# A change to a kernel

A Trainium2 kernel in raw Bass. Each change is traced through the code before it is run; then its result is given, and at the end why.

## The kernel

This version passes the check below. Parts that the changes do not touch are left out, as marked.

~~~python
import concourse.bass as bass
from concourse import mybir
from contextlib import ExitStack
P = 128
def gnn_two_layers(nc, x, src, dst, w_l_t, b_l, w_r_t, w_self_t, b_self, w_neigh_t, b_neigh, gamma, beta, out):
    f32, f16, bf16, i32 = mybir.dt.float32, mybir.dt.float16, mybir.dt.bfloat16, mybir.dt.int32
    ALU, ACT, AX = mybir.AluOpType, mybir.ActivationFunctionType, mybir.AxisListType
    ds = bass.ds
    N, D = x.shape
    E = src.shape[0]
    T = -(-N // P)
    LAST = N - (T - 1) * P
    KC = D // P
    U = 16
    H = U // 2
    EC = -(-(-(-E // P)) // U) * U
    EFULL, EREST = E // EC, E - E // EC * EC
    GROUP = (2, 2)
    GROUPS = [-(-(-(-E // (P * g)) + T - 1) * g // U) * U // g for g in GROUP]
    assert all((E + T * (P * g - 1)) // (P * g) <= n for n, g in zip(GROUPS, GROUP))
    CHUNKS = [n * g for n, g in zip(GROUPS, GROUP)]
    WIN = P * GROUP[0]
    NWIN = -(-E // WIN)
    WB = 4
    WP = NWIN // WB
    WREST = E - (NWIN - 1) * WIN
    assert WB * WP == NWIN and GROUPS[0] <= 512 and NWIN + T - 1 <= GROUPS[0]
    CW = max(CHUNKS)
    EPS = 1e-5
    GB = 8
    SB = 8
    PB = 4
    TW = 2 * D + 4
    XS = 14
    HS = 10
    assert D ** 0.5 * 2 ** HS < 65504
    BATCH = 7
    NOWHERE = 8191
# ... lines 39 to 41 left out
    with ctx:
        def sb(name, shape, dt):
            return ctx.enter_context(nc.sbuf_tensor(name, shape, dt))
        def sem(name):
            return ctx.enter_context(nc.semaphore(name))
        tri = sb("tri", [P, P], f32)
        ones = sb("ones", [P, P], f32)
        ident = sb("ident", [P, P], f32)
# ... lines 50 to 55 left out
        flat = sb("flat", [P, 6 * EC], f32)
# ... lines 57 to 85 left out
        MB = PB
        RB = (3, 2)
        ACT_CLEARS = 4
        RANKING = CHUNKS[0] // U - EC // U
        RIDE = U // GROUP[0]
        AHEAD = T - RANKING * RIDE
        assert 1 <= AHEAD <= MB
        HC = EC // 2
        MARK = 2.0 ** 18
# ... lines 95 to 110 left out
        HB = 4
        apart = sb("apart", [P, 2 * HB, P], f16)
        row_unit = sb("row_unit", [P, 1], f32)
        PAIR = [0, 1, 2, 0, 1, 2, 0, 1]
        G1 = GROUP[1]
        assert len(PAIR) * G1 == U and CHUNKS[1] % (2 * U) == 0
        def pair_before(q):
            return next(d for d in range(1, len(PAIR) + 1) if PAIR[(q - d) % len(PAIR)] == PAIR[q])
# ... lines 119 to 131 left out
        w_a = sb("w_a", [P, KC, D], f32)
        w_b = sb("w_b", [P, KC, D], f32)
        pick = [w[0:T, :, :].rearrange("p k n -> p (k n)").bitcast(f16).rearrange("p (b m) -> p b m", m=P) for w in (w_a, w_b)]
        PICK = 2 * KC * D // P
        vec = [where[:, :, :].bitcast(f32).rearrange("p a c -> p (a c)")[:, k * D:(k + 1) * D] for k in range(3)]
        vec += [edges[:, :, :].bitcast(f32).rearrange("p a c -> p (a c)")[:, k * D:(k + 1) * D] for k in range(2)]
        OB = 4
        plain = rows[:, :, :].rearrange("p b w -> p (b w)")
        own = plain[:, 0:2 * OB * D].bitcast(f32).rearrange("p (b d) -> p b d", b=OB)
# ... lines 141 to 143 left out
        mean_nb = flat[:, 0:2 * D].rearrange("p (b d) -> p b d", b=2)
        t_nb = flat[:, 2 * D:4 * D].rearrange("p (b d) -> p b d", b=2)
        t_own = flat[:, 4 * D:6 * D].rearrange("p (b d) -> p b d", b=2)
# ... lines 147 to 164 left out
        ps = ctx.enter_context(nc.psum_tensor("ps", [P, 8, 512], f32))
        tables = [nc.dram_tensor(f"table{l}", [T * P, TW], f16, kind="Internal").ap() for l in range(2)]
        h_dram = nc.dram_tensor("h_scratch", [T * P, D], f32, kind="Internal").ap()
        u_dram = nc.dram_tensor("u_scratch", [T * P, D], f32, kind="Internal").ap()
        hb_dram = nc.dram_tensor("hb_scratch", [T * P, D], f32, kind="Internal").ap()
# ... lines 170 to 177 left out
        s_w = sem("s_w")
# ... lines 179 to 195 left out
        lists = {0: {}, 1: {}}
# ... lines 197 to 210 left out
        s_tr = sem("s_tr")
        s_tc = sem("s_tc")
        s_proj = sem("s_proj")
        s_var = sem("s_var")
# ... lines 215 to 249 left out
        XG = 12
        def chunk0(layer):
            return layer * CHUNKS[0]
        def group0(layer):
            return layer * GROUPS[0]
        def slot_tiles(slots, k):
            return (T - 1 - k) // slots + 1
        def stored(layer, t, k):
            n = (t - k) // 2 + 1
            return 32 * n if layer == 0 else 32 * slot_tiles(2, k) + 16 * n
        def loaded(layer, t, k):
            return 16 * (layer * slot_tiles(OB, k) + (t - k) // OB + 1)
        def over_tiles(eng, body):
            for t in range(OB):
                body(t, t)
            with eng.Fori(1, T // OB - 1) as i:
                for k in range(OB):
                    body(OB * i + k, k)
            for t in range(T // OB * OB - OB, T):
                body(t, t % OB)
        def mod2(t, k):
            return k % 2
        FULL16 = EFULL // 16 * 16
        @block.sync
        def _(sp):
# ... lines 275 to 284 left out
                                     "(p j) -> p j", j=WIN)).then_inc(s_wins, 16)
                sp.dma_start(win_i[a][WP - 1:WP, WB - 1, 0:WREST],
                             given[(NWIN - 1) * WIN:E].rearrange("(p j) -> p j", p=1)).then_inc(s_wins, 16)
            for k in range(4):
                sp.dma_start(acc[:, k * XG:(k + 1) * XG, 0:D],
                             x[k * XG * P:(k + 1) * XG * P, :].rearrange("(t p) d -> p t d", p=P)).then_inc(s_x[k], 16)
            sp.dma_start(acc[0:LAST, T - 1, 0:D], x[(T - 1) * P:N, :]).then_inc(s_x[4], 16)
            with sp.Fori(0, T // BATCH) as i:
                for k in range(BATCH):
                    sp.wait_ge(s_high, BATCH * i + k + 1)
                    sp.wait_ge(s_low, BATCH * i + k + 1)
                    sp.wait_ge(s_tail, BATCH * i + k + 1)
                    sp.dma_start(tables[0][ds((BATCH * i + k) * P, P), :], rows[:, k, :]).then_inc(s_tab[k], 16)
            for layer in range(2):
                wa, wb = ((w_l_t, w_r_t), (w_neigh_t, w_self_t))[layer]
                if layer:
                    sp.wait_ge(s_proj, T)
                else:
                    sp.wait_ge(lists[1]["placed"], EC)
                    for n, a in enumerate((b_l, b_self, b_neigh, gamma, beta)):
                        sp.dma_start(vec[n], a.rearrange("(o d) -> o d", o=1).to_broadcast([P, D])).then_inc(s_vec, 16)
                sp.dma_start(w_a[:], wa.rearrange("(k p) n -> p k n", p=P)).then_inc(s_w, 16)
                sp.dma_start(w_b[:], wb.rearrange("(k p) n -> p k n", p=P)).then_inc(s_w, 16)
                source = (x, h_dram)[layer]
                target = (h_dram, out)[layer]
                def load(t, k, n=P):
                    sp.dma_start(own[0:n, k, :], source[ds(t * P, n), :] if not isinstance(t, int)
                                 else source[t * P:t * P + n, :]).then_inc(s_own[k], 16)
                    if layer == 1:
                        sp.dma_start(u_in[k], u_dram[ds(t * P, P), :] if not isinstance(t, int)
                                     else u_dram[t * P:t * P + P, :]).then_inc(s_uin[k], 16)
                        sp.dma_start(hb[:, k, :], hb_dram[ds(t * P, P), :] if not isinstance(t, int)
                                     else hb_dram[t * P:t * P + P, :]).then_inc(s_hbin[k], 16)
                def tile(t, k):
                    rows_of = (lambda a: a[t * P:t * P + n, :]) if isinstance(t, int) else (lambda a: a[ds(t * P, n), :])
                    if layer == 0:
                        n = P
                        sp.wait_ge(s_res, t + 1)
                        sp.dma_start(rows_of(target), res[:, k % 2, :]).then_inc(s_st[k % 2], 16)
                        sp.dma_start(rows_of(tables[1]), res_tab[:, k % 2, :]).then_inc(s_st[k % 2], 16)
                    else:
                        n = LAST if isinstance(t, int) and t == T - 1 else P
                        if not isinstance(t, int) or t + OB < T:
                            sp.wait_ge(s_y, t + 1)
                            load(t + OB, k)
                        sp.wait_ge(s_out, t + 1)
                        sp.dma_start(rows_of(target), res[0:n, k % 2, :]).then_inc(s_st[k % 2], 16)
                        return
                    if not isinstance(t, int) or t + OB < T:
                        last = isinstance(t, int) and t + OB == T - 1
                        load(t + OB, k, LAST if last else P)
                if layer == 1:
                    for k in range(2):
                        sp.wait_ge(s_st[k], stored(0, T - 1 - (T - 1 - k) % 2, k))
                    def side(t):
                        sp.dma_start(hin, h_dram[t * P:t * P + P, :] if isinstance(t, int)
                                     else h_dram[ds(t * P, P), :]).then_inc(s_lin, 16)
                    def side_store(t):
                        sp.wait_ge(s_lev, t + 1)
                        sp.dma_start(u_dram[t * P:t * P + P, :] if isinstance(t, int)
                                     else u_dram[ds(t * P, P), :], uout).then_inc(s_lst, 16)
                    def beta_store(t):
                        sp.wait_ge(s_lhb, t + 1)
                        sp.dma_start(hb_dram[t * P:t * P + P, :] if isinstance(t, int)
                                     else hb_dram[ds(t * P, P), :], hbout).then_inc(s_hst, 16)
                    side(0)
                    beta_store(0)
# ... lines 352 to 370 left out
        def _(pool):
# ... lines 372 to 377 left out
            nc.gpsimd.memset(tri[:], 1.0).then_inc(s_sel, 1)
            nc.gpsimd.memset(ident[:], 0.0).then_inc(s_sel, 1)
            nc.gpsimd.memset(ones[:], 1.0).then_inc(s_const, 1)
            nc.gpsimd.memset(zeros[:], 0.0)
# ... lines 382 to 384 left out
            nc.gpsimd.affine_select(out=tri[:], in_=tri[:], compare_op=ALU.is_gt, fill=0.0, base=0,
                                    pattern=[[1, P]], channel_multiplier=-1).then_inc(s_const, 1)
            nc.gpsimd.affine_select(out=ident[:], in_=ident[:], compare_op=ALU.not_equal, fill=1.0, base=0,
                                    pattern=[[1, P]], channel_multiplier=-1).then_inc(s_const, 1)
            pool.wait_ge(s_scale, 1)
# ... lines 390 to 393 left out
            def tails(i, first=False):
                for k in range(BATCH):
                    if not first:
                        pool.wait_ge(s_tab[k], 16 * i)
                    nc.gpsimd.tensor_copy(rows[:, k, 2 * D:2 * D + 4].bitcast(i32),
                                          tail[:, ds(BATCH * i + k, 1), :].rearrange("p o c -> p (o c)").bitcast(i32)).then_inc(s_tail, 1)
            tails(0, first=True)
            with pool.Fori(1, T // BATCH) as i:
                tails(i)
            for layer in range(2):
# ... lines 404 to 407 left out
                    def clear(t, k):
                        pool.wait_ge(s_mean, t + 1)
                        nc.gpsimd.tensor_copy(acc[:, ds(t, 1), :].rearrange("p o d -> p (o d)"),
                                              zeros[:]).then_inc(s_zero, 1)
# ... lines 412 to 414 left out
                def gathers(i, first=False):
                    for k in range(U):
                        if k % H == 0:
                            pool.wait_ge(s_idx, (layer * CHUNKS[0]) // H + 2 * i + k // H + 1)
                        if not (first and k < GB):
# ... lines 420 to 422 left out
                            pool.wait_ge(s_sel, 2)
                            pool.wait_ge(s_mm, used)
                        nc.gpsimd.indirect_dma_start(
                            out=rows[:, k % GB, :], out_offset=None, in_=tables[layer][:, :],
                            in_offset=bass.IndirectOffsetOnAxis(ap=idx_ring[:, k:k + 1], axis=0),
                        ).then_inc(s_row[k % GB], 16)
                def far_gathers(i, first=False):
                    for k in range(2 * U):
# ... lines 431 to 433 left out
                        if not (first and k < U):
# ... lines 435 to 437 left out
                            pool.wait_ge(s_sel, 2)
                            pool.wait_ge(s_mm, used)
                        nc.gpsimd.indirect_dma_start(
                            out=rows1[k % U], out_offset=None, in_=tables[1][:, :],
# ... lines 442 to 453 left out
            def biases(t, k):
                bias = bias_of[k % 2]
                if not (isinstance(t, int) and t < 2):
                    pool.wait_ge(s_ub, t - 1)
                nc.gpsimd.tensor_scalar(bias, vec[2], has[:, ds(t, 1)], None, ALU.mult).then_inc(s_bb, 1)
                pool.wait_ge(s_bb, t + 1)
                pool.wait_ge(s_uin[k], 16 * ((t - k) // OB + 1))
                nc.gpsimd.tensor_tensor(u_in[k], u_in[k], bias, ALU.add).then_inc(s_ub, 1)
# ... lines 462 to 464 left out
        def _(dve):
            V = nc.vector
            steps = [0]
            chain = [v]
            def link(ins):
                steps[0] += 1
                ins.then_inc(chain[0], 1)
                dve.wait_ge(chain[0], steps[0])
            def loop(n, per, body, start=0):
                begun = steps[0]
                with dve.Fori(start, n) as i:
                    steps[0] = begun + (i - start) * per
                    body(i)
                steps[0] = begun + (n - start) * per
# ... lines 479 to 487 left out
            dve.wait_ge(s_const, 4)
            V.scalar_tensor_tensor(tri_mark[:], ident[:], MARK, tri[:], ALU.mult, ALU.add).then_inc(s_mark, 1)
            dve.wait_ge(s_edges, 16 * 9)
            link(V.tensor_tensor(pos[:, 0:EC], edges[:, 1, :], dst_next, ALU.is_gt))
# ... lines 492 to 512 left out
            def maxima(k0, k1):
                for k in range(k0, k1):
                    tiles = slice(k * XG, min((k + 1) * XG, T))
                    dve.wait_ge(s_x[k], 16)
                    link(V.tensor_reduce(top[:, tiles], acc[:, tiles, 0:D], AX.X, ALU.max, apply_absolute_value=True))
# ... lines 518 to 527 left out
            def make_mask(s, n, b):
                if n >= MB:
                    dve.wait_ge(s["used"], n - MB + 1)
                V.tensor_scalar(mask[n % MB], binf[:], iota_bin[:, b:b + 1], None, ALU.is_equal).then_inc(s["mask"], 1)
            def bin_starts(layer):
                key, other, s = edges[:, 1 - layer, :], edges[:, layer, :], lists[layer]
                g = GROUP[layer]
                link(V.tensor_scalar(inta, key, 7, None, ALU.arith_shift_right))
# ... lines 536 to 543 left out
                for b in range(MB, T):
                    make_mask(s, b, b)
                dve.wait_ge(s["used"], T)
                halves = "p (h c) -> p h c"
                link(V.tensor_copy(count_of.rearrange(halves, h=2), ps[0:T, 6:8, 0:HC]))
# ... lines 549 to 571 left out
            def bin_rank(layer, b):
                s = lists[layer]
                halves = "p (h c) -> p h c"
                dve.wait_ge(s["used"], T + b + 1)
                if b:
                    dve.wait_ge(s["max"], b)
                at = 2 * (b % RB[layer])
                V.tensor_tensor(pos.rearrange(halves, h=2), pos.rearrange(halves, h=2), ps[:, at:at + 2, 0:HC],
                                ALU.max).then_inc(s["max"], 1)
                if b + MB < T:
                    make_mask(s, T + b + MB, b + MB)
            def places(layer):
                dve.wait_ge(lists[layer]["max"], T)
                link(V.tensor_scalar(inta, pos, -MARK, None, ALU.add))
                link(V.tensor_scalar(intb, inta, 7, None, ALU.arith_shift_right))
                link(V.tensor_copy(hi, intb))
                link(V.tensor_scalar(intb, inta, 127, None, ALU.bitwise_and))
                link(V.tensor_copy(lo, intb))
            def unpack(layer):
                s, n = lists[layer], CHUNKS[layer]
                dve.wait_ge(s["placed"], EC)
                halves = "p (h c) -> p h c"
                v2i, v2h = (flat[:, k * 1024:k * 1024 + n].bitcast(i32) for k in (0, 1))
                link(V.tensor_copy(v2i.rearrange(halves, h=2), ps[:, 2:4, 0:n // 2]))
                link(V.tensor_scalar(v2h, v2i, 8, None, ALU.arith_shift_right))
                link(V.scalar_tensor_tensor(g_idx[layer][:].rearrange(halves, h=2), ps[:, 0:2, 0:n // 2], 8.0,
                                            v2h.rearrange(halves, h=2), ALU.mult, ALU.add))
                link(V.tensor_scalar(v2h, v2i, 255, None, ALU.bitwise_and))
                link(V.tensor_scalar(g_loc[layer][:], v2h, -1.0, None, ALU.add))
            dve.wait_ge(s_flag, 3)
            flag = dve.value_load(unsorted[0:1, 0:1], min_val=0, max_val=1)
            with dve.If(flag > 0):
                outer, steps[0], chain[0] = steps[0], 0, v_gen
                bin_starts(0)
                for b in range(T):
                    bin_rank(0, b)
                places(0)
                def bin_column(c, k, first=False):
                    s = lists[0]
                    col = PB * c + k
                    if not first:
                        dve.wait_ge(s["placed"], col - PB + 1)
                    V.tensor_scalar(put1[:, k, :], iota_node[:], lo[:, ds(col, 1)], val1[:, ds(col, 1)],
                                    ALU.is_equal, ALU.mult)
                    V.tensor_scalar(put2[:, k, :], iota_node[:], lo[:, ds(col, 1)], val2[:, ds(col, 1)],
                                    ALU.is_equal, ALU.mult)
                    V.tensor_scalar(where[:, k, 0:CHUNKS[0]], iota_chunk[:, 0:CHUNKS[0]], hi[:, ds(col, 1)], None,
                                    ALU.is_equal).then_inc(s["where"], 1)
                for k in range(PB):
                    bin_column(0, k, first=True)
                with dve.Fori(1, EC // PB) as c:
                    for k in range(PB):
                        bin_column(c, k)
                unpack(0)
                steps[0], chain[0] = outer, v
            bin_starts(1)
            dve.wait_ge(s_bound, T - 2 * XG)
            link(V.tensor_scalar(top[:], top[:], 2.0 ** -60, None, ALU.max))
            link(V.tensor_scalar(top[:].bitcast(i32), top[:].bitcast(i32), 0x7F800000, None, ALU.bitwise_and))
            link(V.tensor_scalar(scale[:], top[:], 2.0 ** -XS, None, ALU.mult))
            V.reciprocal(inv[:], scale[:]).then_inc(s_scale, 1)
            dve.wait_ge(s_scale, 1)
            def hand_over(layer, i, half):
                V.tensor_copy(loc_ring[:, half * H:half * H + H], g_loc[layer][:, ds(i * U + half * H, H)])
                V.tensor_copy(idx_ring[:, half * H:half * H + H],
                              g_idx[layer][:, ds(i * U + half * H, H)]).then_inc(s_idx, 1)
            def low(t):
                k = t % BATCH
                dve.wait_ge(s_high, t + 1)
                V.scalar_tensor_tensor(rows[:, k, D:2 * D], acc[:, t, 0:D], inv[:, t:t + 1], rows[:, k, 0:D], ALU.mult,
                                       ALU.subtract).then_inc(s_low, 1)
# ... lines 643 to 649 left out
            def hot(layer, i, k, first):
                n = chunk0(layer) + U * i + k
                dve.wait_ge(s_row[k % GB], 16 * (chunk0(layer) // GB + (U // GB) * i + k // GB + 1))
                assert SB == GB
                V.tensor_scalar(onehot[:, k % SB, :], iota_node[:], loc_ring[:, k:k + 1],
                                rows[:, k % GB, 2 * D:2 * D + 2].bitcast(f32), ALU.is_equal, ALU.mult).then_inc(s_hot, 1)
            def add(layer, i, q, first=False):
                g = GROUP[layer]
                done = group0(layer) + U // g * i + q
                tile = dve.value_load(g_tile[layer][0:1, ds(U // g * i + q, 1)], min_val=0, max_val=T - 1)
                if not (first and q == 0):
                    dve.wait_ge(s_acc, done)
                dve.wait_ge(s_mm, chunk0(layer) + U * i + g * (q + 1))
                part = ps[:, 4 + 2 * (q % 2):6 + 2 * (q % 2), :].rearrange("p b c -> p (b c)")[:, 0:D + 1]
                tile_acc = acc[:, ds(tile, 1), :].rearrange("p o d -> p (o d)")
                V.tensor_tensor(tile_acc, tile_acc, part, ALU.add).then_inc(s_acc, 1)
            def spots(i, k, first):
                s, col = lists[1], U * i + k
                if k == 0:
                    if not first:
# ... lines 670 to 685 left out
            def evict(t):
                dve.wait_ge(s_lproj, t + 1)
                if not (isinstance(t, int) and t == 0):
                    dve.wait_ge(s_lst, 16 * t)
                V.tensor_tensor(uout, ps[:, 1, :], vec[1], ALU.add).then_inc(s_lev, 1)
            def add_beta(t):
                dve.wait_ge(s_lin, 16 * (t + 1))
                if not (isinstance(t, int) and t == 0):
                    dve.wait_ge(s_hst, 16 * t)
                V.tensor_tensor(hbout, hin, vec[4], ALU.add).then_inc(s_lhb, 1)
            def chunks(layer, i, first=False, last=False, place=None, rank=False):
                g = GROUP[layer]
                for k in range(U):
                    if k % H == 0 and not (first and layer == 0 and k == 0):
                        dve.wait_ge(s_hot, chunk0(layer) + U * i + k)
                    if k == 0:
                        hand_over(layer, i, 1)
                        dve.wait_ge(s_idx, (layer * CHUNKS[0]) // H + 2 * i + 1)
                    if k == H and not last:
                        hand_over(layer, i + 1, 0)
                        dve.wait_ge(s_idx, (layer * CHUNKS[0]) // H + 2 * i + 2)
                    if place is not None:
                        spots(place, k, isinstance(place, int) and place == 0)
                    hot(layer, i, k, first and layer == 0)
                    if rank and k % g == g - 1:
                        bin_rank(1, AHEAD + RIDE * i + k // g)
                    if k % g == 0 and k // g >= 2:
                        add(layer, i, k // g - 2, first and layer == 0)
                    elif k % g == 0 and not first:
                        add(layer, i - 1, U // g - 2 + k // g)
                if last:
                    add(layer, i, U // g - 2)
                    add(layer, i, U // g - 1)
            def hand_batch(j, slot):
                V.tensor_scalar(loc_ring[:, slot * H:slot * H + H], g_loc[1][:, ds(j * H, H)], -1.0, None, ALU.mult)
                V.tensor_copy(idx_ring[:, slot * H:slot * H + H], g_idx[1][:, ds(j * H, H)]).then_inc(s_idx, 1)
            def add_group(i, q):
                n = 2 * len(PAIR) * i + q
                tile = dve.value_load(g_tile[1][0:1, ds(n, 1)], min_val=0, max_val=T - 1)
                dve.wait_ge(s_acc, group0(1) + n)
                dve.wait_ge(s_mm, chunk0(1) + G1 * (n + 1))
                pair = PAIR[q % len(PAIR)]
                part = ps[:, 2 + 2 * pair:4 + 2 * pair, :].rearrange("p b c -> p (b c)")[:, 0:D + 1]
                tile_acc = acc[:, ds(tile, 1), :].rearrange("p o d -> p (o d)")
                V.tensor_tensor(tile_acc, tile_acc, part, ALU.add).then_inc(s_acc, 1)
            def adds(i, last=False, side=(None, None), beside=(None, None)):
                for q in range(2 * len(PAIR)):
                    b = G1 * q // H
                    if G1 * q % H == 0 and not (last and b >= 2):
                        hand_batch(2 * U // H * i + b + 2, (b + 2) % 4)
                    if q % len(PAIR) == 2 and beside[q // len(PAIR)] is not None:
                        add_beta(beside[q // len(PAIR)])
                    if q % len(PAIR) == len(PAIR) - 1 and side[q // len(PAIR)] is not None:
                        evict(side[q // len(PAIR)])
                    add_group(i, q)
            for layer in range(2):
                iters = CHUNKS[layer] // U
                if layer == 0:
                    dve.wait_ge(s_zero, 7)
                    for i in range(RANKING):
                        chunks(0, i, first=(i == 0), rank=True)
                    places(1)
                    chunks(0, RANKING, place=0)
                    with dve.Fori(1, EC // U - 1) as c:
                        chunks(0, c + RANKING, place=c)
                    chunks(0, iters - 1, last=True, place=EC // U - 1)
                    unpack(1)
                else:
                    dve.wait_ge(s_hot, CHUNKS[0])
                    dve.wait_ge(s_mm, CHUNKS[0])
                    for j in range(2):
                        hand_batch(j, j)
                    dve.wait_ge(s_zero, 7 + T)
                    adds(0, side=(None, 0), beside=(0, 1))
                    with dve.Fori(1, T // 2) as i:
                        adds(i, side=(2 * i - 1, 2 * i), beside=(2 * i, 2 * i + 1))
                    adds(T // 2, side=(T - 2, T - 1), beside=(T - 1, None))
                    with dve.Fori(T // 2 + 1, iters // 2 - 1) as i:
                        adds(i)
                    adds(iters // 2 - 1, last=True)
                dve.wait_ge(s_acc, group0(layer) + GROUPS[layer])
                link(V.tensor_scalar(rdeg[:], acc[:, :, D], 1.0, None, ALU.max))
                link(V.tensor_scalar(has[:], acc[:, :, D], 1.0, None, ALU.min))
                V.reciprocal(rdeg[:], rdeg[:]).then_inc(s_deg, 1)
                if layer == 0:
                    dve.wait_ge(s_vec, 16 * 5)
                    for k in range(2):
                        V.memset(res_tab[:, k, 2 * D:2 * D + 2].bitcast(f32), 2.0 ** -HS)
                        V.memset(res_tab[:, k, 2 * D + 2:2 * D + 4].bitcast(bf16), 2.0 ** HS)
                if layer == 1:
                    break
                begun, per = steps[0], 6
                def tile(t, k):
                    steps[0] = begun + t * per
                    part, slot = ps[:, 4 + 2 * (k % 2), :], k % 2
                    dve.wait_ge(s_proj, t + 1)
                    link(V.scalar_tensor_tensor(r, vec[0], has[:, ds(t, 1)], part, ALU.mult, ALU.add))
                    link(V.tensor_tensor(r, r, own[:, k, :], ALU.add))
                    V.bn_stats(st[:], r).then_inc(v, 1)
                    steps[0] += 1
                    now = steps[0] if isinstance(steps[0], int) else dve.to_reg(steps[0])
                    dve.wait_ge(s_edges, 16 * 9)
                    dve.wait_ge(v, now)
                    V.bn_aggr(mv[:], st[:]).then_inc(s_var, 1)
                    dve.wait_ge(s_var, t + 1)
                    dve.wait_ge(s_sd, t + 1)
                    link(V.reciprocal(rs[:], sd[:]))
                    if not (isinstance(t, int) and t < 2):
                        dve.wait_ge(s_st[slot], stored(0, t - 2, slot))
                    link(V.tensor_scalar(res[:, slot, :], r, mv[:, 0:1], rs[:, 0:1], ALU.subtract, ALU.mult))
                    link(V.tensor_scalar(res_tab[:, slot, 0:D], res[:, slot, :], 2.0 ** HS, None, ALU.mult))
                    V.scalar_tensor_tensor(res_tab[:, slot, D:2 * D], res[:, slot, :], 2.0 ** HS,
                                           res_tab[:, slot, 0:D], ALU.mult, ALU.subtract).then_inc(s_res, 1)
                    if isinstance(t, int):
                        assert steps[0] == begun + (t + 1) * per, (steps[0], begun, t)
                over_tiles(dve, tile)
            def since(count, t, n):
                if not (isinstance(t, int) and t < n):
                    dve.wait_ge(count, t - n + 1)
            def relus(t, k):
                x1, col = rr[k % 2], slice(k, k + 1)
                dve.wait_ge(s_pp, t + 1)
                dve.wait_ge(s_ub, t + 1)
                since(s_sqa, t, 2)
                since(s_y1, t, 2)
                V.scalar_tensor_tensor(x1, ps[:, 4 + k, :], rdeg[:, ds(t, 1)], u_in[k], ALU.mult, ALU.add).then_inc(s_ev, 1)
                dve.wait_ge(s_ev, t + 1)
                dve.wait_ge(s_own[k], loaded(1, t, k))
                V.scalar_tensor_tensor(x1, x1, 0.0, own[:, k, :], ALU.max, ALU.add, accum_out=sum_a[:, col]).then_inc(s_sum, 1)
                dve.wait_ge(s_sum, t + 1)
                V.tensor_scalar(nm_a[:, col], sum_a[:, col], -1.0 / D, None, ALU.mult).then_inc(s_na, 1)
            def centre(t, k):
                col = slice(k, k + 1)
                dve.wait_ge(s_na, t + 1)
                since(s_out, t, OB)
                V.scalar_tensor_tensor(yy[k], rr[k % 2], nm_a[:, col], vec[3], ALU.add, ALU.mult).then_inc(s_y1, 1)
                dve.wait_ge(s_da, t + 1)
                V.reciprocal(rs_a[:, col], sd_a[:, col]).then_inc(s_ra, 1)
            def outer_sums(t, k):
                col = slice(k, k + 1)
                dve.wait_ge(s_y1, t + 1)
                dve.wait_ge(s_ra, t + 1)
                dve.wait_ge(s_hbin[k], loaded(0, t, k))
                V.scalar_tensor_tensor(yy[k], yy[k], rs_a[:, col], hb[:, k, :], ALU.mult, ALU.add,
                                       accum_out=sum_b[:, col]).then_inc(s_y, 1)
                dve.wait_ge(s_y, t + 1)
                V.tensor_scalar(nm_b[:, col], sum_b[:, col], -1.0 / D, None, ALU.mult).then_inc(s_nm, 1)
            def factors(t, k):
                col = slice(k, k + 1)
                dve.wait_ge(s_db, t + 1)
                V.reciprocal(rs_b[:, col], sd_b[:, col]).then_inc(s_rb, 1)
                dve.wait_ge(s_rb, t + 1)
                V.tensor_scalar(nb_b[:, col], nm_b[:, col], rs_b[:, col], None, ALU.mult).then_inc(s_nb, 1)
            def norms(t, k):
                relus(t, k)
                if not (isinstance(t, int) and t < 2):
                    factors(t - 2, (k + 2) % OB)
                if not (isinstance(t, int) and t < 1):
                    outer_sums(t - 1, (k + 3) % OB)
                centre(t, k)
# ... lines 846 to 848 left out
            factors(T - 1, (T - 1) % OB)
        @block.tensor
        def _(pe):
            def mm(*args, **kw):
                return nc.tensor.matmul(*args, skip_group_check=True, **kw)
            pe.wait_ge(s_const, 4)
            pe.wait_ge(s_flag, 1)
            mm(ps[:, 0, 64:65], ones[:], bad[:], start=True, stop=True).then_inc(s_flag, 1)
            pe.wait_ge(s_wn, 1)
            for b in range(WB):
                last = mm(ps[0:WP, 0, b:WB], (tri if b == 0 else ones)[0:WP, 0:WP], w_n[:, 0:WB - b],
                          start=(b == 0), stop=(b == WB - 1))
            last.then_inc(s_w0, 1)
            pe.wait_ge(s_whot, WB)
            for bank, lhs in ((1, win_t), (2, win_f[0]), (3, win_f[0]), (4, win_f[1]), (5, win_f[1])):
                at = bank % 2 * P if bank > 1 else 0
                for b in range(WB):
                    last = mm(ps[:, bank, 0:GROUPS[0]], lhs[:, b, at:at + P], w_hot[:, b, :],
                              start=(b == 0), stop=(b == WB - 1))
            last.then_inc(s_win, 1)
            def prepare(layer):
                s = lists[layer]
                pe.wait_ge(s_mark, 1)
                pe.wait_ge(s_pick, 2)
                for b in range(T):
                    pe.wait_ge(s["mask"], b + 1)
                    for h in range(2):
                        last = mm(ps[0:T, 6 + h, 0:HC], unit[:, T - 1 - b:2 * T - 1 - b], mask[b % MB][:, h * HC:(h + 1) * HC],
                                  start=(b == 0), stop=(b == T - 1))
                    last.then_inc(s["used"], 1)
                pe.wait_ge(s["cs"], 1)
                mm(ps[0:T, 6, 0:1], tri[0:T, 0:T], nch[:], start=True, stop=True).then_inc(s["cscol"], 1)
# ... lines 881 to 890 left out
            def rank_bin(layer, b):
# ... lines 892 to 895 left out
                for n in range(3):
                    for h in range(2):
# ... lines 898 to 901 left out
                        else:
                            last = mm(bank, pick[b // PICK][:, b % PICK, :], (start_hi, start_lo)[n - 1][:, cols],
                                      start=False, stop=(n == 2))
                last.then_inc(s["used"], 1)
            def place(layer, col, k, start=False, stop=False):
                s, half = lists[layer], CHUNKS[layer] // 2
                pe.wait_ge(s["where"], col + 1)
                if layer:
                    pe.wait_ge(s["put"], col + 1)
                for n, put in enumerate((put1, put2)):
                    for b in range(2):
                        last = mm(ps[:, 2 * n + b, 0:half], put[:, k % PB, :],
                                  where[:, k % PB, b * half:(b + 1) * half], start=start, stop=stop)
                last.then_inc(s["placed"], 1)
# ... lines 916 to 927 left out
            def side_turn(t):
                pe.wait_ge(s_lin, 16 * (t + 1))
                if not (isinstance(t, int) and t == 0):
                    pe.wait_ge(s_ltc, t)
                for j in range(KC):
                    last = nc.tensor.transpose(ps[:, 0, j * P:(j + 1) * P], hin[:, j * P:(j + 1) * P], ident[:])
                last.then_inc(s_ltr, 1)
            def side_product(t, j):
                if j == 0:
                    pe.wait_ge(s_ltc, t + 1)
                    if not (isinstance(t, int) and t == 0):
                        pe.wait_ge(s_lev, t)
                last = mm(ps[:, 1, :], h_t[:, j * P:(j + 1) * P], w_b[:, j, :], start=(j == 0), stop=(j == KC - 1))
                if j == KC - 1:
                    last.then_inc(s_lproj, 1)
# ... lines 943 to 962 left out
            def row_sums(i, first=False, turn=(None, None), product=(None, None)):
                for r in range(2):
                    for k in range(U):
# ... lines 966 to 968 left out
                        if k % HB == 0:
                            pe.wait_ge(s_hot, chunk0(1) + n + HB)
                        pe.wait_ge(s_row[k], (16 * (chunk0(1) // GB) if k < GB else 0) + 16 * (2 * i + r + 1))
                        if k % G1 == 0 and not (first and r == 0 and q < 3):
                            pe.wait_ge(s_acc, group0(1) + 2 * len(PAIR) * i + len(PAIR) * r + q - pair_before(q) + 1)
# ... lines 974 to 983 left out
            for layer in range(2):
                iters = CHUNKS[layer] // U
                if layer == 0:
# ... lines 987 to 991 left out
                    sums(0, iters - 1, placing=EC // U - 1)
                else:
                    pe.wait_ge(s_w, 32 * 2)
                    pe.wait_ge(s_res, T)
                    row_sums(0, first=True, turn=(0, 1), product=(None, 0))
                    with pe.Fori(1, T // 2) as i:
                        row_sums(i, turn=(2 * i, 2 * i + 1), product=(2 * i - 1, 2 * i))
                    row_sums(T // 2, turn=(T - 1, None), product=(T - 2, T - 1))
                    with pe.Fori(T // 2 + 1, iters // 2) as i:
                        row_sums(i)
                pe.wait_ge(s_acc, group0(layer) + GROUPS[layer])
                if layer == 1:
                    break
                pe.wait_ge(s_w, 32)
                def turn(t, k):
                    g = layer * T + t
                    pe.wait_ge(s_mean, g + 1)
                    if not (isinstance(g, int) and g == 0):
                        pe.wait_ge(s_tc, g)
                    for j in range(KC):
                        nc.tensor.transpose(ps[:, 0, j * P:(j + 1) * P], mean_nb[:, k % 2, j * P:(j + 1) * P], ident[:])
                    pe.wait_ge(s_own[k % OB], loaded(layer, t, k % OB))
                    for j in range(KC):
                        last = nc.tensor.transpose(ps[:, 1, j * P:(j + 1) * P], own[:, k % OB, j * P:(j + 1) * P], ident[:])
                    last.then_inc(s_tr, 1)
                def tile(t, k):
                    g = layer * T + t
                    if not (isinstance(t, int) and t == T - 1):
                        turn(t + 1, k + 1)
                    pe.wait_ge(s_tc, g + 1)
                    if not (isinstance(g, int) and g < 2):
                        pe.wait_ge(s_res, g - 1)
                    for n, (lhs, w) in enumerate(((t_nb, w_a), (t_own, w_b))):
                        for j in range(KC):
                            last = mm(ps[:, 4 + 2 * (k % 2), :], lhs[:, k % 2, j * P:(j + 1) * P], w[:, j, :],
                                      start=(n == 0 and j == 0), stop=(n == 1 and j == KC - 1))
                    last.then_inc(s_proj, 1)
                turn(0, 0)
                over_tiles(pe, tile)
            def turn_sum(t, k):
                if not (isinstance(t, int) and t < OB):
                    pe.wait_ge(s_ptc, t - OB + 1)
                for j in range(KC):
                    last = nc.tensor.transpose(ps[:, k % OB, j * P:(j + 1) * P],
                                               acc[:, t, j * P:(j + 1) * P], ident[:])
                last.then_inc(s_pt, 1)
            def project(t, k):
                if not (isinstance(t, int) and t >= T - 3):
                    turn_sum(t + 3, k + 3)
                pe.wait_ge(s_ptc, t + 1)
                if not (isinstance(t, int) and t < OB):
                    pe.wait_ge(s_ev, t - OB + 1)
                for j in range(KC):
                    last = mm(ps[:, 4 + k, :], part_t[k % OB][:, j * P:(j + 1) * P], w_a[:, j, :],
                              start=(j == 0), stop=(j == KC - 1))
                last.then_inc(s_pp, 1)
# ... lines 1048 to 1052 left out
        def _(act):
# ... lines 1054 to 1066 left out
            for k, (b0, b1) in enumerate(((0, PICK), (PICK, T))):
                nc.scalar.activation(pick[k][:, 0:b1 - b0, :], ident[0:T, b0:b1].rearrange("p (b o) -> p b o", o=1)
                                     .to_broadcast([T, b1 - b0, P]), ACT.Copy, scale=2.0).then_inc(s_pick, 1)
            for k in range(2, 5):
                act.wait_ge(s_x[k], 16)
# ... lines 1072 to 1076 left out
            def high(i, first=False):
                for k in range(BATCH):
                    if not first:
                        act.wait_ge(s_tab[k], 16 * i)
                    nc.scalar.activation(rows[:, k, 0:D], acc[:, ds(BATCH * i + k, 1), 0:D].rearrange("p o d -> p (o d)"),
                                         ACT.Copy, scale=inv[:, ds(BATCH * i + k, 1)]).then_inc(s_high, 1)
            def clear(i):
                act.wait_ge(s_low, BATCH * i + BATCH)
                nc.scalar.activation(acc[:, BATCH * i:BATCH * i + BATCH, :] if isinstance(i, int) else acc[:, ds(BATCH * i, BATCH), :],
                                     zeros[:, 0:1].rearrange("p (a b) -> p a b", a=1).to_broadcast([P, BATCH, D + 1]),
                                     ACT.Copy).then_inc(s_zero, 1)
            high(0, first=True)
            with act.Fori(1, T // BATCH) as i:
# ... lines 1090 to 1092 left out
            def puts(c, first=False):
                s = lists[1]
                for k in range(2 * PB):
                    col = 2 * PB * c + k
                    if k % PB == 0:
                        act.wait_ge(s["spot"], col + PB)
                    if not (first and k < PB):
                        act.wait_ge(s["placed"], col - PB + 1)
                    nc.scalar.activation(put1[:, k % PB, :], spot[:, k, :], ACT.Copy, scale=val1[:, ds(col, 1)])
                    nc.scalar.activation(put2[:, k % PB, :], spot[:, k, :], ACT.Copy,
                                         scale=val2[:, ds(col, 1)]).then_inc(s["put"], 1)
            puts(0, first=True)
            with act.Fori(1, EC // (2 * PB)) as c:
                puts(c)
            act.wait_ge(s_deg, 1)
            def mean(t, k):
                if not (isinstance(t, int) and t < 2):
                    act.wait_ge(s_tr, t - 1)
                nc.scalar.activation(mean_nb[:, k % 2, :], acc[:, ds(t, 1), 0:D].rearrange("p o d -> p (o d)"),
                                     ACT.Copy, scale=rdeg[:, ds(t, 1)]).then_inc(s_mean, 1)
            def turned(t, k):
                act.wait_ge(s_tr, t + 1)
                if not (isinstance(t, int) and t < 2):
                    act.wait_ge(s_proj, t - 1)
                nc.scalar.activation(t_nb[:, k % 2, :], ps[:, 0, :], ACT.Copy)
                nc.scalar.activation(t_own[:, k % 2, :], ps[:, 1, :], ACT.Copy).then_inc(s_tc, 1)
            def tile(t, k):
                if not (isinstance(t, int) and t + 2 >= T):
                    mean(t + 2, k)
                if not (isinstance(t, int) and t + 1 >= T):
                    turned(t + 1, k + 1)
                act.wait_ge(s_var, t + 1)
                nc.scalar.activation(sd[:], mv[:, 1:2], ACT.Sqrt, bias=eps[:]).then_inc(s_sd, 1)
            mean(0, 0)
            mean(1, 1)
            turned(0, 0)
            over_tiles(act, tile)
            def side_turned(t):
                act.wait_ge(s_ltr, t + 1)
                if not (isinstance(t, int) and t == 0):
                    act.wait_ge(s_lproj, t)
                nc.scalar.activation(h_t, ps[:, 0, :], ACT.Copy).then_inc(s_ltc, 1)
            def hots(i, first=False, turn=(None, None)):
                for j in range(2 * U // HB):
# ... lines 1137 to 1159 left out
            def sum_turned(t, k):
                act.wait_ge(s_pt, t + 1)
                if not (isinstance(t, int) and t < OB):
                    act.wait_ge(s_pp, t - OB + 1)
                nc.scalar.activation(part_t[k % OB], ps[:, k % OB, :], ACT.Copy).then_inc(s_ptc, 1)
            def spread_a(t, k):
                col = slice(k, k + 1)
                act.wait_ge(s_na, t + 1)
                nc.scalar.activation(junk[0], rr[k % 2], ACT.Square, bias=nm_a[:, col],
                                     accum_out=sq_a[:, col]).then_inc(s_sqa, 1)
                act.wait_ge(s_sqa, t + 1)
                nc.scalar.activation(sd_a[:, col], sq_a[:, col], ACT.Sqrt, bias=eps[:], scale=1.0 / D).then_inc(s_da, 1)
            def spread_b(t, k):
                col = slice(k, k + 1)
                act.wait_ge(s_nm, t + 1)
                nc.scalar.activation(junk[1], yy[k], ACT.Square, bias=nm_b[:, col],
                                     accum_out=sq_b[:, col]).then_inc(s_sqb, 1)
                act.wait_ge(s_sqb, t + 1)
                nc.scalar.activation(sd_b[:, col], sq_b[:, col], ACT.Sqrt, bias=eps[:], scale=1.0 / D).then_inc(s_db, 1)
            def result(t, k):
                slot, col = k % 2, slice(k, k + 1)
                act.wait_ge(s_nb, t + 1)
                act.wait_ge(s_st[slot], stored(1, t - 2, slot) if not (isinstance(t, int) and t < 2)
                            else stored(0, T - 1 - (T - 1 - slot) % 2, slot))
                nc.scalar.activation(res[:, slot, :], yy[k], ACT.Identity, scale=rs_b[:, col],
                                     bias=nb_b[:, col]).then_inc(s_out, 1)
            def finish(t, k):
                spread_a(t, k)
                if not (isinstance(t, int) and t + 3 >= T):
                    sum_turned(t + 3, k + 3)
                if not (isinstance(t, int) and t < 2):
                    result(t - 2, (k + 2) % OB)
                if not (isinstance(t, int) and t < 1):
                    spread_b(t - 1, (k + 3) % OB)
# ... lines 1194 to 1199 left out
def kernel(x, src, dst, L0_gnn_W_l, L0_gnn_b_l, L0_gnn_W_r, L1_gnn_W_self, L1_gnn_b_self, L1_gnn_W_neigh,
# ... lines 1201 to 1210 left out
    for name, a in given:
        a = np.ascontiguousarray(a)
        arrays[f"in_{name}"] = a
        args.append(nc.dram_tensor(f"in_{name}", a.shape, mybir.dt.from_np(a.dtype), kind="ExternalInput").ap())
    out = nc.dram_tensor("out_0", arrays["in_x"].shape, mybir.dt.float32, kind="ExternalOutput").ap()
# ... lines 1216 to 1219 left out
~~~

## The check

Each version is built for the chip and then run in the instruction-level simulator with its race detector on. The run must end, and the outputs must be finite and agree with the reference within bounds. A version can fail by a data race, a semaphore race, a deadlock, NaN or inf, wrong values, a read of memory that it has not written, or a refusal by the build. The simulator fills memory that was never written with NaN and refuses most reads of bytes that still belong to an earlier tile.

## Change 1, to the kernel above

~~~diff
--- before.py
+++ after.py
@@ -300,11 +300,13 @@
                 if layer:
                     sp.wait_ge(s_proj, T)
                 else:
+                    sp.wait_ge(lists[1]["used"], 2 * T)
+                sp.dma_start(w_a[:], wa.rearrange("(k p) n -> p k n", p=P)).then_inc(s_w, 16)
+                sp.dma_start(w_b[:], wb.rearrange("(k p) n -> p k n", p=P)).then_inc(s_w, 16)
+                if layer == 0:
                     sp.wait_ge(lists[1]["placed"], EC)
                     for n, a in enumerate((b_l, b_self, b_neigh, gamma, beta)):
                         sp.dma_start(vec[n], a.rearrange("(o d) -> o d", o=1).to_broadcast([P, D])).then_inc(s_vec, 16)
-                sp.dma_start(w_a[:], wa.rearrange("(k p) n -> p k n", p=P)).then_inc(s_w, 16)
-                sp.dma_start(w_b[:], wb.rearrange("(k p) n -> p k n", p=P)).then_inc(s_w, 16)
                 source = (x, h_dram)[layer]
                 target = (h_dram, out)[layer]
                 def load(t, k, n=P):
@@ -591,7 +593,7 @@
                 s, n = lists[layer], CHUNKS[layer]
                 dve.wait_ge(s["placed"], EC)
                 halves = "p (h c) -> p h c"
-                v2i, v2h = (flat[:, k * 1024:k * 1024 + n].bitcast(i32) for k in (0, 1))
+                v2i, v2h = (flat[:, k:k + n].bitcast(i32) for k in ((6 * D, 6 * D + n) if layer else (0, 1024)))
                 link(V.tensor_copy(v2i.rearrange(halves, h=2), ps[:, 2:4, 0:n // 2]))
                 link(V.tensor_scalar(v2h, v2i, 8, None, ALU.arith_shift_right))
                 link(V.scalar_tensor_tensor(g_idx[layer][:].rearrange(halves, h=2), ps[:, 0:2, 0:n // 2], 8.0,
@@ -749,7 +751,6 @@
                     with dve.Fori(1, EC // U - 1) as c:
                         chunks(0, c + RANKING, place=c)
                     chunks(0, iters - 1, last=True, place=EC // U - 1)
-                    unpack(1)
                 else:
                     dve.wait_ge(s_hot, CHUNKS[0])
                     dve.wait_ge(s_mm, CHUNKS[0])
@@ -768,6 +769,7 @@
                 link(V.tensor_scalar(has[:], acc[:, :, D], 1.0, None, ALU.min))
                 V.reciprocal(rdeg[:], rdeg[:]).then_inc(s_deg, 1)
                 if layer == 0:
+                    unpack(1)
                     dve.wait_ge(s_vec, 16 * 5)
                     for k in range(2):
                         V.memset(res_tab[:, k, 2 * D:2 * D + 2].bitcast(f32), 2.0 ** -HS)
@@ -1009,10 +1011,10 @@
                     if not (isinstance(g, int) and g == 0):
                         pe.wait_ge(s_tc, g)
                     for j in range(KC):
-                        nc.tensor.transpose(ps[:, 0, j * P:(j + 1) * P], mean_nb[:, k % 2, j * P:(j + 1) * P], ident[:])
+                        nc.tensor.transpose(ps[:, 5, j * P:(j + 1) * P], mean_nb[:, k % 2, j * P:(j + 1) * P], ident[:])
                     pe.wait_ge(s_own[k % OB], loaded(layer, t, k % OB))
                     for j in range(KC):
-                        last = nc.tensor.transpose(ps[:, 1, j * P:(j + 1) * P], own[:, k % OB, j * P:(j + 1) * P], ident[:])
+                        last = nc.tensor.transpose(ps[:, 7, j * P:(j + 1) * P], own[:, k % OB, j * P:(j + 1) * P], ident[:])
                     last.then_inc(s_tr, 1)
                 def tile(t, k):
                     g = layer * T + t
@@ -1114,8 +1116,8 @@
                 act.wait_ge(s_tr, t + 1)
                 if not (isinstance(t, int) and t < 2):
                     act.wait_ge(s_proj, t - 1)
-                nc.scalar.activation(t_nb[:, k % 2, :], ps[:, 0, :], ACT.Copy)
-                nc.scalar.activation(t_own[:, k % 2, :], ps[:, 1, :], ACT.Copy).then_inc(s_tc, 1)
+                nc.scalar.activation(t_nb[:, k % 2, :], ps[:, 5, :], ACT.Copy)
+                nc.scalar.activation(t_own[:, k % 2, :], ps[:, 7, :], ACT.Copy).then_inc(s_tc, 1)
             def tile(t, k):
                 if not (isinstance(t, int) and t + 2 >= T):
                     mean(t + 2, k)
~~~

### Trace

1. The hunks in order.
 - SP: the `w_a`/`w_b` loads move ahead of the `vec` loads; for layer 0 they now follow `lists[1]["used"] >= 2*T` rather than `placed >= EC`.
 - `unpack`: for layer 1 its scratch moves from `flat` columns 0 and 1024 to 6D and 6D+n.
 - DVE: `unpack(1)` moves from before the degree code to after `s_deg`.
 - PE `turn`: the transposes go to PSUM banks 5 and 7 instead of 0 and 1.
 - ACT `turned`: it reads banks 5 and 7.

2. Does the early weight load overwrite `pick`? `pick` is the f16 view of partitions 0:T of `w_a` and `w_b`. ACT writes it under `s_pick`, and PE reads it in `rank_bin`. `prepare` posts `used` T times (`last.then_inc(s["used"], 1)` per b), and `rank_bin` posts it once per bin from its last matmul. T is 49, because four loads of XG=12 tiles precede tile T-1. After bin 48 the count is 98 = 2T. The Trainium skill's tensor-engine page says matmuls complete in program order and a completion increment on the last covers the earlier ones, so 98 means every `pick` read has ended. List 0, when taken, is earlier in DVE program order and is ranked before list 1. Closed for `pick`; other views of these buffers, if any, are in left-out lines.

3. Are the `s_w` counts still sound? Layer 0 posts 32 and PE waits 32. Layer 1 loads follow `s_proj >= T`, whose products come after that wait, and PE then waits 64. No two layers are in flight together. The `vec` loads alias `where` and `edges`, and still follow `placed >= EC`.

4. Can SP stall on the new wait? Reaching 98 needs DVE masks and `bin_rank`, run inside `chunks(0, i, rank=True)`. Those need the table stores, which SP issues before this loop. Nothing that ranking needs follows the wait in SP's printed code; `placed` is reached later, as before.

5. Does the new scratch fit `flat`, [P, 6*EC]? PICK = 2*KC*D/P must give two views covering 49 bins: D=384 gives 18 and 36 in all; D=512 gives 32 and 64 in all. One bank holds a `D`-wide product, so D=512 and 6D=3072. `1 <= AHEAD <= 4` with RIDE=8 forces RANKING=6, AHEAD=1, so n=EC+96. The end is 3072+2n = 2EC+3264, which needs EC >= 816. E itself is not printed. CHUNKS divisible by 32 and at most 1024 allow EC of 832, 864, 896 or 928, and also 800 or lower. At 832, n=928 and the end is 4928 of 4992; at 800 it would be 4864 of 4800. The constraint leaves room in the upper cases only, and the exact value rests on an unprinted input shape.

6. Does the scratch collide with work now running beside it? After `s_deg`, ACT writes `mean_nb` at 0:2D, then `t_nb` and `t_own` up to 6D. The scratch starts at 6D, so these are disjoint. Were the old `flat` contents finished with? `hi`, `lo` and `val*` serve column placing, and `unpack` begins with `dve.wait_ge(s["placed"], EC)`. Remaining aliases are in left-out lines.

7. Are the placing results still in banks 0–3 at the later time? `sums` accumulates in 4–7, `turn` now uses 5 and 7, and `tile` products use `4 + 2 * (k % 2)`, banks 4 and 6. PE next touches 0–3 in `row_sums`, after `pe.wait_ge(s_res, T)`. DVE posts `s_res` only after `unpack`, whose operations are linked. Nothing overwrites the results.

8. Do banks 5 and 7 conflict? Before turning, PE waits for all layer-0 `s_acc`, so DVE has read the last parts. First trip: turn(0) writes 5/7, ACT reads on `s_tr >= 1`, posts `s_tc=1`; turn(1) waits `s_tc >= 1`. Middle trip t=20: turn(21) waits `s_tc >= 21`. Last: tile(48) skips turn and waits `s_tc >= 49`, so ACT is done before `row_sums` takes banks 5/7. DVE reads only banks 4/6 in this phase. A transpose's flag clear stays in its own bank, so the open products in 4/6 are untouched.

9. Do the DVE step counts survive? `unpack` adds its linked increments before `begun, per = steps[0], 6`, so `tile` counts from the new base. Readers of `g_idx[1]` and `g_loc[1]` start with `hand_batch`, later on DVE and after the links. `rdeg` and `has` are not altered by `unpack`.

10. No fault follows from the printed lines. The riskiest access is the weight DMA over `pick`, closed by `sp.wait_ge(lists[1]["used"], 2 * T)`; the delayed read of banks 0–3 is closed by the switch to 5/7 and `s_res`. Residual doubt is the length of `flat` and hidden aliases. The forecast is a pass.

Verdict before the run: it passes the check (chance of passing: 83 in 100).

### Result

The version passed the check.

## Why change 1 passed

A near version failed with a data race:

~~~text
RaceCondition: Single-core race (core 0)
WRITE(w_a) without proper synchronization with prior op READ(w_a) which is PE instruction #138, but this WRITE is only synchronized with PE instructions through #132. The current op is SDMA packets on HWDGE queue of SP (qSPDynamicHW) engines 0,1,2,3,4,5,6,7,8,9,10,11,12,13,14,15 (#72 on engine 0).
Prior Instruction I-8191 :  PE Matmult out=[dt.float32@ps_set+1536:[[4096, 128], [1, 416]]] in=[dt.float16@flat_set+1248:[[9984, 49], [1, 416]], dt.float16@w_a_set+128:[[4096, 49], [1, 128]]] start_tensor_calc=False stop_tensor_calc=True tile_size=(64, 128) tile_position=(0, 0)  update:S[s_used1]++1
[cut]
~~~

From that version to this one:

~~~diff
--- before.py
+++ after.py
@@ -301,5 +301,5 @@
                     sp.wait_ge(s_proj, T)
                 else:
-                    sp.wait_ge(lists[1]["used"], T)
+                    sp.wait_ge(lists[1]["used"], 2 * T)
                 sp.dma_start(w_a[:], wa.rearrange("(k p) n -> p k n", p=P)).then_inc(s_w, 16)
                 sp.dma_start(w_b[:], wb.rearrange("(k p) n -> p k n", p=P)).then_inc(s_w, 16)
~~~

The risky move is the weight DMA. Until ranking ends, `w_a` and `w_b` also hold `pick`, which `rank_bin` feeds to PE. `prepare` posts `used` T times from matmuls that read `unit` and `mask`; ranking posts T more, one from the last matmul of each bin. In the near version SP waited only for T, a count `prepare` alone supplies before any ranking of that list.

The message shows the consequence: the SP DMA's WRITE(w_a) is not ordered after PE #138. That matmul reads `w_a` over 49 partitions, writes bank 3 (offset 1536) and posts `s_used1`. Offset 128 selects pick block 1, so it is likely bin 1.

Its strides also give the unprinted sizes: 4096 f16 is KC*D = 2048 floats, and 9984 f16 is 6*EC = 4992 floats, so EC = 832. The wait for `2 * T`, 98, covers the last bin. The rule comes from the code and the message; the TensorE page adds that matmuls complete in program order.

The delayed `unpack(1)` holds for two reasons. `turn` now uses banks 5 and 7, leaving placed results in 0–3, and the scratch starts at 6D = 3072, just past the columns that ACT writes, and ends at 3072 + 2*928 = 4928 of 4992.

The trace in hindsight. The forecast was right. Step 2 decided it and names the aliasing that the near run exposed. One false phrase, in step 8: "DVE reads only banks 4/6 in this phase". `unpack(1)` now runs after `s_deg` and reads banks 0–3 there too; banks 5 and 7 remain clear of it. Step 6's closure is incomplete: the `placed` wait inside `unpack` comes after `s_deg`, so it does not hold back ACT's `mean_nb` writes. What else lives in `flat`, and step 7's banks for `sums`, rested on left-out lines. The message settles step 5: EC is 832, n is 928, so 64 columns remain. The pass settles hidden `flat` aliases for the simulated run, not for the chip.

To carry over. When a DMA into an aliased buffer is moved earlier, count every phase that posts to the semaphore it waits on, and require a count that cannot be reached before the last read of the old contents that the wait is to cover has ended.
